# A change to a kernel

A Trainium2 kernel in raw Bass. Each change is traced through the code before it is run; then its result is given, and at the end why.

## The inputs

The reference program's inputs, by name, type and shape:

~~~text
x: float32 [2, 1024, 640]
ctx_768: float32 [2, 2048, 384]
L0_xattn_Wq: float32 [640, 640]
L0_xattn_Wk: float32 [384, 640]
L0_xattn_Wv: float32 [384, 640]
L0_xattn_Wq_ca: float32 [4, 640]
L0_xattn_Wk_ca: float32 [384, 640]
L0_xattn_Wv_ca: float32 [384, 640]
L0_xattn_Wout: float32 [640, 640]
L0_xattn_b_out: float32 [640]
~~~

## The kernel

This version passes the check below. Parts that the changes do not touch are left out, as marked.

~~~python
from contextlib import ExitStack
import concourse.bass as bass
from concourse import mybir
import numpy as np
F32 = mybir.dt.float32
F32R = mybir.dt.float32r
ALU = mybir.AluOpType
ACT = mybir.ActivationFunctionType
AX = mybir.AxisListType.X
P = 128
B, SQ, HID = 2, 1024, 640
SKV, CD, NT = 2048, 384, 4
SK = SKV - NT
NH = 8
D = HID // NH
SCALE = float(D) ** -0.5
MC, KC = HID // P, CD // P
HT = NH * NT
K3 = 3 * HT
CH = 512
HALF = HID // 2
KT = SKV // P
LASTK = SK - (KT - 1) * P
ST = SQ // P
G = B * NH
DA = D + 1
# ... lines 27 to 34 stand in the diff
PIECES = (2, 3, 2, 3, 3, 2, 3, 3, 2, 3, 3, 3)
POOL_T = (4,)
SPLIT_AT = 1
def gather_index():
    return np.linspace(0, CD - 1, SQ).astype(np.int64)
def products(a, b):
    return ((a[0], b[0]), (a[0], b[1]), (a[1], b[0]))
class Scope:
    def __init__(self, nc, stack):
        self.nc, self.stack = nc, stack
    def sb(self, name, shape, dt=F32):
        return self.stack.enter_context(self.nc.sbuf_tensor(name, shape, dt))
    def place_before(self, name, shape, dt=F32):
        with self.nc.sbuf_tensor(name, shape, dt) as t:
            return t
    def psum(self, name, shape, dt=F32):
        return self.stack.enter_context(self.nc.psum_tensor(name, shape, dt))
# ... lines 52 to 58 stand in the diff
        self.kb = [sb("kb0", [P, SKV], F32R)]
        self.qb = [sb("qb0", [P, SQ], F32R)]
        self.v_f = sb("v_f", [P, 1, KT * D])
        self.v_s = [self.split_values(s, 0)]
        self.one = sb("one", [P, 1])
        self.mpart = sb("mpart", [P, 2, ST, SKV // CH])
        self.mtop = sb("mtop", [P, 2, ST])
        self.mneg = sb("mneg", [P, 2, ST], F32R)
        self.mx_ps = None
        self.qk_in = [sem(f"at_qk_in{p}") for p in range(2)]
        self.qkb_in = [sem(f"at_qkb_in{p}") for p in range(2)]
        self.neg_in = [sem(f"at_neg_in{p}") for p in range(2)]
        self.v_in, self.vh_done, self.v_split = sem("at_v_in"), sem("at_v_hi"), sem("at_v_split")
# ... lines 72 to 78 stand in the diff
        self.o_act = sem("at_o_act")
        self.den_in = [sem(f"at_den_in{p}") for p in range(2)]
        self.rden_done = [sem(f"at_rden{p}") for p in range(2)]
        self.rden_out, self.rbc_in, self.norm_done = sem("at_rden_out"), sem("at_rbc_in"), sem("at_norm")
        self.hs_out = [sem(f"at_hs_out{p}") for p in range(2)]
    @staticmethod
    def split_values(s, p):
        return s.sb(f"v_hi{p}", [P, KT, DA], F32R), s.sb(f"v_lo{p}", [P, KT, DA], F32R)
    def second(self, s):
# ... lines 88 to 94 stand in the diff
        pool.wait_ge(self.kb_ones, p + 1)
        pool.memset(self.v_s[p][0][:, :, D:DA].bitcast(F32), 1.0).then_inc(self.v_ones, 1)
        pool.memset(self.v_s[p][1][:, :, D:DA].bitcast(F32), 0.0).then_inc(self.v_ones, 1)
    def load_a(self, sp, scratch, i, p):
        r = lambda off, n: bass.ds((2 * i + p) * D + off, n)
        f = lambda x: x.bitcast(F32)
        for dst, src in (
            (f(self.qa[p][0:D, :]), scratch["qh"][r(0, D), :]),
            (f(self.qa[p][D:P, :]), scratch["qh"][r(0, LO_A), :]),
            (f(self.ka[p][0:D, :]), scratch["kh"][r(0, D), :]),
# ... lines 105 to 134 left out
    def score_piece(self, pe, i, p, k):
# ... lines 136 to 140 left out
        if k >= 2 or not isinstance(i, int) or i or p:
            pe.wait_ge(self.mx_done, n - 1)
        pe.matmul(self.mx_ps[k % 2][:, 0:w], self.qa[p][:, qt:SQ:ST], self.ka[p][:, c * CH:c * CH + w],
                  start=True, stop=True).then_inc(self.mx_full, 1)
    def max_piece(self, dve, i, p, k):
# ... lines 146 to 149 left out
        dve.tensor_reduce(self.mpart[:, p, qt, c:c + 1], self.mx_ps[k % 2][:, 0:w], AX, ALU.max
                          ).then_inc(self.mx_done, 1)
    def top(self, dve, i, p):
        g = 2 * i + p
        dve.wait_ge(self.mx_done, (g + 1) * MXN)
# ... lines 155 to 161 left out
    def spread(self, eng, scratch, i, p):
# ... lines 163 to 171 left out
        eng.dma_start(self.rbc[:, None, :], scratch["rden"][None, bass.ds(g, 1), :].to_broadcast([D, 1, SQ])
                      ).then_inc(self.rbc_in, 16)
    def normalise(self, pool, g, p):
        pool.wait_ge(self.rbc_in, g * 16 + 32)
        pool.tensor_tensor(self.o_raw[p][0:D, :], self.o_raw[p][0:D, :], self.rbc[:], ALU.mult
                           ).then_inc(self.norm_done, 1)
        pool.wait_ge(self.norm_done, g + 2)
    def put(self, eng, scratch, g, p):
        eng.wait_ge(self.norm_done, g + 2)
        eng.dma_start(scratch["hs"][bass.ds(g * D, D), :], self.o_raw[p][0:D, :]).then_inc(self.hs_out[p], 16)
# ... lines 182 to 198 stand in the diff
        u_all = kept["u"]
        ctx_in = [s.sem(f"pj_ctx_in{i}") for i in range(2)]
        ctx_hi, ctx_lo = s.sem("pj_ctx_hi"), s.sem("pj_ctx_lo")
        x_in, x_hi, x_lo = s.sem("pj_x_in"), s.sem("pj_x_hi"), s.sem("pj_x_lo")
        full, hi_done, done = s.sem("pj_full"), s.sem("pj_hi"), s.sem("pj_done")
        ring_out = [outer.sem(f"pj_ring_out{i}") for i in range(RING)]
        v_out = [outer.sem(f"pj_v_out{i}") for i in range(2)]
        w_in = [s.sem(f"pj_w_in{n}") for n in range(4)]
        ctx0_in, x0_in = s.sem("pj_ctx0_in"), s.sem("pj_x0_in")
        w_hi, w_lo = s.sem("pj_w_hi"), s.sem("pj_w_lo")
        ca_in, ca_hi, ca_lo = s.sem("pj_ca_in"), s.sem("pj_ca_hi"), s.sem("pj_ca_lo")
        top_done = s.sem("pj_top_done")
        flat = v_t[:].rearrange("p a h t d -> p (a h t d)")
        n_k = KC * HID
# ... lines 213 to 226 left out
        NJ = len(jobs)
# ... lines 228 to 230 left out
        last = {(kind, c): n for n, (kind, c, _) in enumerate(jobs)}
        last_m = last["m", 0]
# ... lines 233 to 237 left out
        assert NR % RING == 0
        ctxT = d["ctxT"].rearrange("b (m p) s -> p b m s", p=P)
        xT = d["xT"].rearrange("b (m p) s -> p b m s", p=P)
        with nc.Block() as block:
            @block.gpsimd
            def _(pool):
                pool.sem_inc(ctx_lo, 2)
                pool.sem_inc(x_lo, 1)
                pool.sem_inc(ca_lo, 1)
                pool.memset(u_all[K3:K3 + 1, :].bitcast(F32), 1.0).then_inc(kept["u_ones"], 1)
# ... lines 248 to 260 stand in the diff
                        if c == 1:
                            pool.wait_ge(w_lo, len(stages))
                            pool.wait_ge(ca_lo, b + 1)
                            pool.dma_start(ca_f[0:K3, None, 0:NH * CD], d["caBD"].rearrange("b k n -> k b n")
                                           [:, bass.ds(b, 1), :]).then_inc(ca_in, 16)
            @block.sync
            def _(sp):
                for n, (name, stage) in enumerate(stages):
                    sp.dma_start(stage, d[name].rearrange("(m p) n -> p m n", p=P)).then_inc(w_in[n], 16)
                    if name == "wk":
                        sp.dma_start(ctx_f[0][:], ctxT[:, 0:1, :, 0:CH]).then_inc(ctx0_in, 16)
                    if name == "wqca":
                        sp.dma_start(x_f[:], xT[:, 0:1, :, 0:CH]).then_inc(x0_in, 16)
# ... lines 274 to 288 stand in the diff
                            if kind == "q":
                                to = scratch["qh"], scratch["ql"]
                            at = (bass.ds(b * HID + m * P, P), slice(c * CH, (c + 1) * CH))
                            sp.wait_ge(hi_done, b * NSP + ns + 1)
                            sp.dma_start(to[0][at], hi[:].bitcast(F32)).then_inc(ring_out[nr % RING], 16)
                            sp.wait_ge(done, b * NJ + n + 1 + 8)
                            sp.dma_start(to[1][at], lo[:].bitcast(F32)).then_inc(ring_out[nr % RING], 16)
                            nr += 1
                        if kind in "kqu":
                            ns += 1
                        if kind == "v" and m == (3, 1):
                            sp.wait_ge(done, b * NJ + n + 1 + 8)
# ... lines 301 to 308 stand in the diff
                    act.sem_inc(ring_out[i], 32)
                def split_ctx(b, c):
                    if b or c:
                        act.wait_ge(ctx_in[c % 2], (b * (NS // 2) + c // 2 + c % 2) * 16)
                    else:
                        act.wait_ge(ctx0_in, 16)
                    act.wait_ge(full, b * NJ + read_ctx(c - 2))
                    act.activation(ctx_s[c % 2][0][:], ctx_f[c % 2][:, 0], ACT.Copy).then_inc(ctx_hi, 1)
                def split_x(b, q):
# ... lines 318 to 321 left out
                    act.wait_ge(full, b * NJ + read_x(q - 1))
                    act.activation(x_s[0][:], x_f[:, 0], ACT.Copy).then_inc(x_hi, 1)
                def split_ca(b):
                    act.wait_ge(ca_in, (b + 1) * 16)
                    act.wait_ge(full, b * NJ + NJ)
                    act.activation(ca[0:K3, :], ca_f[0:K3, 0:NH * CD], ACT.Copy).then_inc(ca_hi, 1)
                for n, (name, stage) in enumerate(stages):
                    act.wait_ge(w_in[n], 16)
                    act.activation(w[name][0][:], stage, ACT.Copy).then_inc(w_hi, 1)
# ... lines 331 to 334 left out
                for b in range(B):
# ... lines 336 to 339 left out
                    for n, (kind, c, m) in enumerate(jobs):
# ... lines 341 to 348 left out
                        act.wait_ge(full, b * NJ + n + 1 + NJ)
                        if kind == "u":
                            dst = u_all[0:K3, bass.ds(b * SQ + c * CH, CH)]
                            act.activation(dst, banks[n % 8][0:K3, :], ACT.Copy).then_inc(hi_done, 1)
                        else:
                            act.wait_ge(ring_out[nr % RING], (b * (NR // RING) + nr // RING + 1) * 32)
                            act.activation(ring[nr % RING][0][:], banks[n % 8][:], ACT.Copy).then_inc(hi_done, 1)
                            nr += 1
            @block.vector
            def _(dve):
# ... lines 359 to 364 left out
                def split_x(b, q):
                    dve.wait_ge(x_hi, b * NQ + q + 1)
                    hi, lo = x_s
                    dve.tensor_tensor(lo[:], x_f[:, 0], hi[:].bitcast(F32), ALU.subtract).then_inc(x_lo, 1)
                def split_ca(b):
                    dve.wait_ge(ca_hi, b + 1)
                    rows = slice(HT, 2 * HT)
                    dve.tensor_tensor(ca[rows, :], ca_f[rows, 0:NH * CD], ca[rows, :].bitcast(F32),
                                      ALU.subtract).then_inc(ca_lo, 1)
                def negate_top(b):
                    dve.wait_ge(done, b * NJ + last_m + 1 + 8)
                    dve.tensor_reduce(top[:], part[:], AX, ALU.max).then_inc(top_done, 1)
                    dve.wait_ge(top_done, b * 2 + 1)
                    dve.tensor_scalar(kept["ntop"][:, b, :], top[:], -1.0, None, ALU.mult).then_inc(top_done, 1)
                    dve.wait_ge(top_done, b * 2 + 2)
# ... lines 380 to 388 left out
                for b in range(B):
# ... lines 390 to 393 left out
                    for n, (kind, c, m) in enumerate(jobs):
# ... lines 395 to 401 left out
                        if kind == "m":
                            hc, u = m
                            dve.wait_ge(full, b * NJ + n + 1 + NJ)
# ... lines 405 to 408 left out
                        if kind == "v":
                            t, u = m
                            dve.wait_ge(full, b * NJ + n + 1 + NJ)
                            if t == 0 and u == 0:
                                dve.wait_ge(v_out[c % 2], (b * (NS // 2) + c // 2 + 1) * 16)
                            dve.tensor_copy(v_t[:, c % 2, u * 4:(u + 1) * 4, t, :],
                                            bank[:, 0:HALF].rearrange("p (h d) -> p h d", d=D)).then_inc(done, 1)
# ... lines 416 to 427 left out
            def _(pe):
                pe.sem_inc(done, 8)
                pe.sem_inc(full, NJ)
                for b in range(B):
                    for n, (kind, c, m) in enumerate(jobs):
# ... lines 433 to 437 left out
                        if kind == "q" and m == 0:
                            pe.wait_ge(x_lo, b * NQ + c + 1 + 1)
                        pe.wait_ge(done, b * NJ + n + 1)
                        if kind == "m":
                            hc, u = m
                            if (hc, u) == (0, 0):
                                pe.wait_ge(ca_lo, b + 2)
                                pe.wait_ge(done, b * NJ + last["u", NQ - 1] + 1 + 8)
                            at = hc // KC * CD + hc % KC
                            pe.matmul(bank[:], ca[0:K3, at:at + (P - 1) * KC + 1:KC],
                                      u_all[0:K3, bass.ds(b * SQ + u * CH, CH)], start=True, stop=True
                                      ).then_inc(full, 1)
                            continue
                        nk = {"k": KC, "v": KC, "q": MC, "u": MC}[kind]
                        mm = None
                        for k in range(nk):
# ... lines 454 to 468 left out
                            for i, (a, y) in enumerate(pairs):
                                mm = pe.matmul(to, a, y, start=k == 0 and i == 0, stop=k == nk - 1 and i == 2)
                        mm.then_inc(full, 1)
        def written(eng):
            for i in range(RING):
                eng.wait_ge(ring_out[i], 32 + B * NR // RING * 32)
            for i in range(2):
                eng.wait_ge(v_out[i], 16 + B * NS // 2 * 16)
        return written
def shift_tokens(sp, kept, ca, b):
    for h in range(NH):
        row = ca[K3:K3 + 1, h * CD:(h + 1) * CD].rearrange("o (p c) -> o p c", c=KC)
        sp.dma_start(row.bitcast(F32), kept["ntop"][:, b, h * KC:(h + 1) * KC].bitcast(F32)
                     ).then_inc(kept["ntop_in"][b], 16)
def tokens(nc, kept, heads_at, written, d, scratch):
    with ExitStack() as stack:
        s = Scope(nc, stack)
# ... lines 486 to 500 stand in the diff
        r2 = s.sb("r2", [P, B, KC * NH])
        p2 = s.sb("p2", [P, B, KC, HT])
        f_ps = [s.psum(f"f_ps{i}", [P, CH]) for i in range(2)]
        s_ps = [s.psum(f"s_ps{i}", [P, 2, CH]) for i in range(2)]
# ... lines 505 to 515 stand in the diff
        ntop_in = kept["ntop_in"]
        s_full, e_done, pv_done = s.sem("tk_s_full"), s.sem("tk_exp"), s.sem("tk_pv")
        raw_done, t_full = s.sem("tk_raw"), s.sem("tk_t_full")
        step = s.sem("tk_step")
        d2_done, e2_done, p2_done = s.sem("tk_d2"), s.sem("tk_e2"), s.sem("tk_p2")
        g_full, g_done = s.sem("tk_g_full"), s.sem("tk_g_done")
        idx = gather_index()
        spans = []
        for c in range(KC):
            q = np.flatnonzero(idx // P == c)
            lo, hi = int(q[0]), int(q[-1]) + 1
            cuts = [lo, CH, hi] if lo < CH < hi else [lo, hi]
            spans += [(c, a, z) for a, z in zip(cuts, cuts[1:])]
        order = (1, 0)
        heads = [(b, h) for b in order for h in range(NH)]
        rows = lambda a: a.rearrange("(m p) n -> p m n", p=P)
        at = heads_at
        at.mx_ps = f_ps
        def maxima(k):
            k -= MAX_FROM * pairs
            return [k] if 0 <= k < MXN else []
        with nc.Block() as block:
            @block.sync
            def _(sp):
                xv = d["x_ones"].rearrange("b (t p) (h d) -> b p t h d", p=P, d=DA)
# ... lines 541 to 550 stand in the diff
                written(sp)
                at.load_a(sp, scratch, 0, 0)
                values(0)
                sp.wait_ge(ca_lo, 1)
                sp.dma_start(onehot, d["onehot"]).then_inc(oh_in, 16)
                sp.wait_ge(at.kb_ones, 1)
                at.load_b(sp, scratch, 0, 0)
                at.load_a(sp, scratch, 0, 1)
                at.shift(sp, 0, 0)
            @block.gpsimd
            def _(pool):
                at.fill_ones(pool, 0)
                pool.memset(at.one[:], 1.0).then_inc(at.one_done, 1)
                pool.wait_ge(at.v_ones, 2)
                pool.wait_ge(at.one_done, 1)
                written(pool)
                at.split_v(pool, scratch, 0, 0)
            @block.scalar
            def _(act):
                def raw_out(n):
                    act.wait_ge(pv_done, (n + 1) * pairs)
# ... lines 572 to 577 stand in the diff
                        act.wait_ge(s_full, k + 1)
                        if k >= 3:
                            act.wait_ge(pv_done, k - 2)
                        act.activation(p1[k % 3][:], s_ps[k % 2][:, :, 0:CD], ACT.Exp,
                                       scale=SCALE).then_inc(e_done, 1)
# ... lines 583 to 600 stand in the diff
                def chained(ins):
                    steps[0] += 1
                    ins.then_inc(step, 1)
                    dve.wait_ge(step, steps[0])
                def fold(n):
                    b, h = heads[n]
                    dve.wait_ge(t_full, n + 1)
                    chained(dve.reciprocal(rden[:, n % 2, :], t_ps[n % 2][:, :, HT]))
                    for c in range(KC):
# ... lines 610 to 615 left out
                def center(b):
                    v = s2[:, b].rearrange("p c (h t) -> p (c h) t", t=NT)
                    chained(dve.tensor_reduce(t2[:, b, :], v, AX, ALU.max))
                    dve.tensor_tensor(v, v, t2[:, b, :, None].to_broadcast([P, KC * NH, NT]),
                                      ALU.subtract).then_inc(d2_done, 1)
                def weigh(i, b):
                    v = s2[:, b].rearrange("p c (h t) -> p (c h) t", t=NT)
                    dve.wait_ge(e2_done, i + 1)
                    chained(dve.tensor_reduce(t2[:, b, :], v, AX, ALU.add))
                    chained(dve.reciprocal(r2[:, b, :], t2[:, b, :]))
                    dve.tensor_tensor(p2[:, b].rearrange("p c (h t) -> p (c h) t", t=NT), v,
                                      r2[:, b, :, None].to_broadcast([P, KC * NH, NT]), ALU.mult).then_inc(p2_done, 1)
                for i in range(2):
# ... lines 629 to 635 stand in the diff
                        t = tok[i][:, :, None, b * NT:(b + 1) * NT].to_broadcast([P, MC, NH, NT])
                        own = mask[:, :, :, None].to_broadcast([P, MC, NH, NT])
                        dve.tensor_tensor(bd[i][:, :, b], t, own, ALU.mult).then_inc(bd_done, 1)
                dve.wait_ge(wk2_full, 1)
                dve.wait_ge(wk2_in, 16)
                for b in range(B):
                    dve.tensor_copy(kept["wk2"][0:D, b, :, 0:HT],
                                    f_ps[0][0:D, :].rearrange("p (h b n) -> p b h n", h=NH, b=B)[:, b]
                                    ).then_inc(wk2_done, 1)
                for k in range(len(heads) * pairs):
                    n, j = divmod(k, pairs)
                    if n == 4 and j == 0:
                        dve.wait_ge(ca_hi, 1)
                        r = slice(HT, 2 * HT)
                        dve.tensor_tensor(ca[0][r, :], ca_f[r, :], ca[0][r, :].bitcast(F32),
                                          ALU.subtract).then_inc(ca_lo, 1)
                    for m in maxima(k):
                        at.max_piece(dve, 0, 0, m)
                        if m == MXN - 1:
# ... lines 655 to 677 stand in the diff
                                               caT[:, c, :], start=c == 0, stop=c == KC - 1)
                        mm.then_inc(tok_full, 1)
                def fold_keys():
                    pe.wait_ge(wqT_in, 16)
                    pe.wait_ge(bd_done, 2 * B)
                    for h in range(NH):
                        for m in range(MC):
                            mm = pe.matmul(f_ps[0][0:D, h * B * HT:(h + 1) * B * HT], wqT[:, m, h * D:(h + 1) * D],
# ... lines 686 to 700 stand in the diff
                    if k % (NH * pairs) == 0:
                        pe.wait_ge(ntop_in[b], 16 * NH)
                        if b == 0:
                            pe.wait_ge(ca_lo, 1)
                    if k >= 2:
                        pe.wait_ge(e_done, k - 1)
                    for t in range(2):
                        st = 2 * j + t
                        mm = pe.matmul(s_ps[k % 2][:, t, 0:CD],
                                       kept["u"][0:K3 + 1, b * SQ + st * P:b * SQ + (st + 1) * P],
                                       ca[b][0:K3 + 1, h * CD:(h + 1) * CD], start=True, stop=True)
                    mm.then_inc(s_full, 1)
                def token_scores(n):
                    b, h = heads[n]
                    if n == 0:
                        pe.wait_ge(wk2_done, B)
                    pe.wait_ge(raw_done, n + 1)
                    for c in range(KC):
                        mm = pe.matmul(t_ps[n % 2][:, c, :], raw[n % 2][:, c * P:(c + 1) * P],
                                       kept["wk2"][:, b, h, :], start=True, stop=True)
                    mm.then_inc(t_full, 1)
                pe.wait_ge(kept["u_ones"], 1)
                total = len(heads) * pairs
                scores(0)
                for k in range(total):
                    n, j = divmod(k, pairs)
                    b, h = heads[n]
                    if k + 1 < total:
                        scores(k + 1)
                    if n == 0 or (b == 0 and h == 0):
                        pe.wait_ge(xn_in[b][j], 32)
                    pe.wait_ge(e_done, k + 1)
                    if j == 0 and n >= 2:
                        pe.wait_ge(raw_done, n - 1)
                        pe.wait_ge(step, 4 * (n - 1))
                    for t in range(2):
                        mm = pe.matmul(acc_ps[n % 2], xn[b][:, 2 * j + t, h, :], p1[k % 3][:, t, :],
                                       start=j == 0 and t == 0, stop=j == pairs - 1 and t == 1)
# ... lines 739 to 745 stand in the diff
                    if k == 5:
# ... lines 747 to 771 stand in the diff
        s_ps = [s.psum(f"at_s_ps{i}", [P, SQ]) for i in range(2)]
        o_ps = s.psum("at_o_ps", [DA, SQ])
        at.mx_ps = [s.psum(f"at_mx_ps{i}", [P, CH]) for i in range(2)]
        s_full, e_done, ph_done = s.sem("at_s_full"), s.sem("at_exp"), s.sem("at_ph")
# ... lines 776 to 778 left out
        wout_in, wout_hi, wout_lo = s.sem("at_wout_in"), s.sem("at_wout_hi"), s.sem("at_wout_lo")
# ... lines 780 to 797 left out
        with nc.Block() as block:
            @block.sync
            def _(sp):
# ... lines 801 to 803 left out
                def body(i, last):
# ... lines 805 to 810 left out
                    if not last:
                        at.shift(sp, i + 1, 0)
                        sp.wait_ge(s_full, (2 * i + 2) * KT)
                        at.load_a(sp, scratch, i + 1, 1)
                        at.load_b(sp, scratch, i + 1, 1)
# ... lines 816 to 822 stand in the diff
            @block.gpsimd
            def _(pool):
                def split_wout(k):
                    m, low = divmod(k, 2)
                    hi, lo = wout
                    if low:
                        pool.wait_ge(wout_hi, m + 1)
                        pool.tensor_tensor(lo[:, m, :], wout_f[:, m, :], hi[:, m, :].bitcast(F32),
                                           ALU.subtract).then_inc(wout_lo, 1)
                    else:
                        pool.wait_ge(wout_in, 16)
# ... lines 834 to 855 left out
                pool.memset(o_raw[1][0:D, :], 1.0).then_inc(o_ones, 1)
# ... lines 857 to 859 left out
                pool.wait_ge(wout_lo, MC)
            @block.scalar
            def _(act):
                def exp(i, j, before=None, between=lambda: None):
# ... lines 864 to 869 left out
                    act.activation(prob[j % PF][0:r, :], s_ps[j % 2][0:r, :], ACT.Exp, scale=SCALE
                                   ).then_inc(e_done, 1)
                    between()
                    act.wait_ge(e_done, n + 1)
                    act.wait_ge(pv_done, n + 1)
                    act.activation(ph[j % PB][0:r, :], prob[j % PF][0:r, :], ACT.Copy).then_inc(ph_done, 1)
                def take(i, p):
# ... lines 877 to 879 left out
                    act.activation(o_raw[p][:], o_ps[:], ACT.Copy).then_inc(at.o_act, 1)
# ... lines 881 to 923 left out
            def _(pe):
                def scores(i, j, between):
# ... lines 926 to 934 left out
                    for a, y, first in ((ka[p], qa[p], True), (kb[p], qb[p], False)):
                        rows = P if first else SHIFT + 1
                        for u in range(2):
                            mm = pe.matmul(s_ps[j % 2][0:r, u * CH:(u + 1) * CH], a[0:rows, t * P:t * P + r],
# ... lines 939 to 942 left out
                def values(i, j, between):
# ... lines 944 to 951 left out
                    for m, (a, y) in enumerate(((hi, ph), (lo, ph), (hi, pl))):
                        for u in range(2):
                            mm = pe.matmul(o_ps[:, u * CH:(u + 1) * CH], a[0:r, t, :],
# ... lines 955 to 981 left out
def output(nc, kept, at, wout, d, scratch, out):
    with ExitStack() as stack:
        s = Scope(nc, stack)
        bias = s.sb("o_bias", [P, HID])
        p2 = [s.sb(f"o_p2_{p}", [HT, P]) for p in range(2)]
# ... lines 987 to 996 left out
        xb, full = s.sem("o_xb"), s.sem("o_full")
# ... lines 998 to 1011 left out
        with nc.Block() as block:
            @block.sync
            def _(sp):
                def body(b, i, last):
                    for p in range(2):
# ... lines 1017 to 1023 left out
                        if isinstance(i, int) and b == 0 and p == 0:
                            sp.dma_start(bias[:], d["bias"].to_broadcast([P, HID])).then_inc(bias_in, 16)
# ... lines 1026 to 1038 left out
            def _(act):
                def split(b, i, p):
                    act.wait_ge(hs_in[p], (b * PAIRS + i + 1) * 16)
                    act.wait_ge(full, b * ST + 2 * i + p + 1)
                    act.activation(hs_s[p][0][:], hs_f[p][:], ACT.Copy).then_inc(hi, 1)
# ... lines 1044 to 1059 left out
            def _(dve):
# ... lines 1061 to 1064 left out
                def body(b, i, last):
                    for p in range(2):
# ... lines 1067 to 1071 left out
                        dve.wait_ge(full, n + 1 + C)
# ... lines 1073 to 1075 left out
                        dve.tensor_tensor(u(o_t[p][:]), ps[p][:, :, 0:HALF], u(x_t[p][:]), ALU.add).then_inc(done, 1)
# ... lines 1077 to 1081 left out
            def _(pe):
                def body(b, i, last):
                    for p in range(2):
# ... lines 1085 to 1093 left out
                        for u in range(2):
                            mm = pe.matmul(ps[p][:, u, 0:HALF], p2[p][:], kept["vw"][:, b, u * HALF:(u + 1) * HALF],
                                           start=False, stop=True)
                        mm.then_inc(full, 1)
                pe.sem_inc(full, C)
                pairs(pe, body)
def program(nc, d, out):
    dram = lambda name, shape: nc.dram_tensor(name, shape, F32, kind="Internal").ap()
    scratch = {
        "kh": dram("k_hi_d", [B * HID, SKV]), "kl": dram("k_lo_d", [B * HID, SKV]),
        "qh": dram("q_hi_d", [B * HID, SQ]), "ql": dram("q_lo_d", [B * HID, SQ]),
        "v": dram("v_d", [G, P, KT * D]), "hs": dram("heads_d", [B * HID, SQ]), "rden": dram("rden_d", [G, SQ]),
    }
    with ExitStack() as stack:
# ... lines 1108 to 1119 stand in the diff
        }
        wq_store = s.place_before("wq_store", [P, 2, MC, HID], F32R)
        wq_flat = s.sb("wq_place", [P, 2 * MC * HID])
        kept["ca1"] = s.place_before("ca1", [P, NH * CD], F32R)
        probs = s.sb("probs", [P, PF - 1, SQ])
        assert (PF - 1) * SQ == NH * CD
        kept["probs"] = [probs[:, i] for i in range(PF - 1)]
        x_flat = kept["x_f"][:].rearrange("p o m n -> p (o m n)")
        n_x, n_k, n_p = ST * NH * DA, KC * HID, 2 * CD
        n_c, n_m = KC * B * NT, MC * NH
        blocks = lambda a, m: a.rearrange("p (m n) -> p m n", m=m)
        kept["xn1"] = wq_flat[:, 0:n_x].rearrange("p (t h d) -> p t h d", t=ST, h=NH)
        kept["p1_0"] = blocks(wq_flat[:, n_x:n_x + n_p], 2)
# ... lines 1133 to 1146 stand in the diff
        output(nc, kept, at, wout, d, scratch, out.rearrange("b s n -> (b s) n"))
def layouts(x, ctx, Wq, Wk, Wv, Wq_ca, Wk_ca, Wv_ca, Wout, b_out):
    ca = ctx[:, SK:, :]
    wqca = np.zeros((NH, D, 3, NH, NT), Wq_ca.dtype)
    ca_bd = np.zeros((B, 3, NH, NT, NH, CD), ctx.dtype)
    for h in range(NH):
        for r in range(3):
            wqca[h, :, r, h, :] = Wq_ca[:, h * D:(h + 1) * D].T
            ca_bd[:, r, h, :, h, :] = ca
    mask = np.zeros((NH, D, NH), np.float32)
# ... lines 1157 to 1162 left out
    onehot = np.zeros((P, SQ), np.float32)
# ... lines 1164 to 1186 left out
~~~

## The check

Each version is built for the chip and then run in the instruction-level simulator with its race detector on. The run must end, and the outputs must be finite and agree with the reference within bounds. A version can fail by a data race, a semaphore race, a deadlock, NaN or inf, wrong values, a read of memory that it has not written, or a refusal by the build. The simulator fills memory that was never written with NaN and refuses most reads of bytes that still belong to an earlier tile.

## Change 1, to the kernel above

~~~diff
--- before.py
+++ after.py
@@ -27,8 +27,7 @@
 LO_A = P - D
 LO_B = D - LO_A
 SHIFT = D + LO_B
-VW_AT = (5, 6)
-MAX_FROM = 7
+MAX_FROM = 6
 PB = 4
 PF = 4
 MXN = ST * SKV // CH
@@ -52,7 +51,7 @@
     def sem(self, name):
         return self.stack.enter_context(self.nc.semaphore(name))
 class Heads:
-    def __init__(self, s, spare):
+    def __init__(self, s, spare, spare2):
         sb, sem = s.sb, s.sem
         self.ka = [sb(f"ka{p}", [P, SKV], F32R) for p in range(2)]
         self.qa = [sb(f"qa{p}", [P, SQ], F32R) for p in range(2)]
@@ -72,7 +71,7 @@
         self.one_done, self.kb_ones, self.v_ones = sem("at_one"), sem("at_kb_ones"), sem("at_v_ones")
         self.mx_full, self.mx_done = sem("at_mx_full"), sem("at_mx_done")
         self.mtop_done, self.neg_done = sem("at_mtop"), sem("at_neg")
-        self.o_raw = [None, spare[0:DA, 0:SQ]]
+        self.o_raw = [spare2[0:DA, 0:SQ], spare[0:DA, 0:SQ]]
         self.den = [None, sb("den1", [P, ST])]
         self.rden = [None, sb("rden1", [P, ST])]
         self.rbc = spare[0:D, SQ:2 * SQ]
@@ -88,7 +87,6 @@
         self.kb.append(s.sb("kb1", [P, SKV], F32R))
         self.qb.append(s.sb("qb1", [P, SQ], F32R))
         self.v_s.append(self.split_values(s, 1))
-        self.o_raw[0] = s.sb("o_raw0", [DA, SQ])
         self.den[0], self.rden[0] = s.sb("den0", [P, ST]), s.sb("rden0", [P, ST])
     def fill_ones(self, pool, p):
         pool.memset(self.kb[p][3 * 32:SHIFT + 1, :].bitcast(F32), 1.0).then_inc(self.kb_ones, 1)
@@ -182,17 +180,17 @@
 def project(nc, outer, kept, w, d, scratch):
     NS = SKV // CH
     NQ = SQ // CH
-    RING = 3
+    RING = 5
     with ExitStack() as stack:
         s = Scope(nc, stack)
         ctx_f = [s.sb(f"ctx_f{i}", [P, 1, KC, CH]) for i in range(2)]
         ctx_s = [(s.sb(f"ctx_hi{i}", [P, KC, CH], F32R), s.sb(f"ctx_lo{i}", [P, KC, CH], F32R)) for i in range(2)]
         x_f = kept["x_f"]
-        ca_f = s.sb("pj_ca_f", [P, MC * HID])
+        ca_f = kept["ca_f"]
         ca = kept["ca1"]
         part = s.sb("pj_part", [P, NH * KC, 2])
         top = s.sb("pj_top", [P, NH * KC])
-        x_s = (s.sb("x_hi", [P, MC, CH], F32R), s.sb("x_lo", [P, MC, CH], F32R))
+        x_s = (kept["x_hi"], s.sb("x_lo", [P, MC, CH], F32R))
         ring = [(s.sb(f"out_hi{i}", [P, CH], F32R), s.sb(f"out_lo{i}", [P, CH], F32R)) for i in range(RING)]
         v_t = s.sb("v_t", [P, 2, NH, CH // P, D])
         banks = [s.psum(f"bank{i}", [P, CH]) for i in range(8)]
@@ -248,13 +246,15 @@
                 for b in range(B):
                     for c in range(NS):
                         if b == 0 and c == 1:
-                            pool.wait_ge(ctx0_in, 16)
+                            pool.wait_ge(w_in[3], 16)
                         pool.wait_ge(ctx_lo, b * NS + c + 1)
                         if b or c:
                             pool.dma_start(ctx_f[c % 2][:], ctxT[:, b:b + 1, :, c * CH:(c + 1) * CH]
                                            ).then_inc(ctx_in[c % 2], 16)
                         if c < NQ and (b or c):
                             q = c
+                            if b == 0:
+                                pool.wait_ge(full, last["v", 0] + 1 + NJ)
                             pool.wait_ge(x_lo, b * NQ + q + 1)
                             pool.dma_start(x_f[:], xT[:, bass.ds(b, 1), :, q * CH:(q + 1) * CH]
                                            ).then_inc(x_in, 16)
@@ -274,15 +274,20 @@
                 for b in range(B):
                     nr = ns = 0
                     for n, (kind, c, m) in enumerate(jobs):
+                        if b == B - 1 and n == last_m + 2:
+                            sp.wait_ge(top_done, 2 * B)
+                            shift_tokens(sp, kept, ca, b)
                         if (b, kind, c, m) == (B - 1, "k", NQ, 0):
                             sp.wait_ge(full, b * NJ + read_x(NQ - 1))
                             sp.wait_ge(x_lo, B * NQ + 1)
                             for t in range(ST):
                                 sp.dma_start(kept["xn1"][:, t], d["x_ones"].rearrange("b (t p) (h d) -> b p t h d", p=P, d=DA)
                                              [1, :, t]).then_inc(kept["xn1_in"][t // 2], 16)
-                            for name in ("wkca", "caT", "mask"):
-                                sp.dma_start(kept[name][:], d[name].rearrange("(m p) n -> p m n", p=P)
+                            for name in ("wkca", "caT", "mask", "wvca"):
+                                sp.dma_start(kept[name], d[name].rearrange("(m p) n -> p m n", p=P)
                                              ).then_inc(kept["small_in"], 16)
+                            sp.wait_ge(ca_lo, B + 1)
+                            sp.dma_start(kept["ca_f"][0:K3, 0:NH * CD], d["caBD"][0]).then_inc(kept["ca0_in"], 16)
                         if kind in "kq":
                             hi, lo = ring[nr % RING]
                             to = scratch["kh"], scratch["kl"]
@@ -301,8 +306,6 @@
                             sp.dma_start(scratch["v"][bass.ds(b * NH, NH), :, c * 4 * D:(c + 1) * 4 * D]
                                          .rearrange("h p n -> p h n"),
                                          v_t[:, c % 2].rearrange("p h t d -> p h (t d)")).then_inc(v_out[c % 2], 16)
-                sp.wait_ge(top_done, 2 * B)
-                shift_tokens(sp, kept, ca, B - 1)
             @block.scalar
             def _(act):
                 for i in range(RING):
@@ -486,15 +489,15 @@
         wqT = s.sb("wqT", [P, MC, HID])
         wout = wqT
         wkca, caT, mask = kept["wkca"], kept["caT"], kept["mask"]
-        wvca = s.sb("wvca", [P, KC, HID])
+        wvca = kept["wvca"]
         tok = [s.sb(f"tok{i}", [P, MC, B * NT]) for i in range(2)]
         bd = [s.sb(f"bd{i}", [P, MC, B, NH, NT]) for i in range(2)]
-        ca_f = s.sb("ca_f", [P, NH * CD])
+        ca_f = kept["ca_f"][:, 0:NH * CD]
         ca = [s.sb("ca0", [P, NH * CD], F32R), kept["ca1"]]
         xn = [s.sb("xn0", [P, ST, NH, DA]), kept["xn1"]]
         onehot = ca_f[:, 0:SQ]
         p1 = [kept["p1_0"]] + [s.sb(f"p1_{i}", [P, 2, CD]) for i in (1, 2)]
-        raw = [kept["raw0"], s.sb("raw1", [DA, CD])]
+        raw = kept["raw"]
         rden = s.sb("tk_rden", [P, 2, KC])
         s2 = s.sb("s2", [P, B, KC, HT])
         t2 = s.sb("t2", [P, B, KC * NH])
@@ -505,11 +508,11 @@
         acc_t = [s.psum(f"acc_t_ps{i}", [P, CH]) for i in range(2)]
         acc_ps = [a[0:DA, 0:CD] for a in acc_t]
         t_ps = [a[:, CD:CD + KC * (HT + 2)].rearrange("p (c n) -> p c n", c=KC) for a in acc_t]
-        wvca_in, wqT_in, wout_in = s.sem("tk_wvca_in"), s.sem("tk_wqT_in"), s.sem("tk_wout_in")
+        wqT_in, wout_in = s.sem("tk_wqT_in"), s.sem("tk_wout_in")
         tok_full, tok_done, bd_done = s.sem("tk_tok_full"), s.sem("tk_tok"), s.sem("tk_bd")
         wk2_in, wk2_full, wk2_done = s.sem("tk_wk2_in"), s.sem("tk_wk2_full"), s.sem("tk_wk2")
         vw_full, vw_done = s.sem("tk_vw_full"), s.sem("tk_vw")
-        ca_in, ca_hi, ca_lo = s.sem("tk_ca_in"), s.sem("tk_ca_hi"), s.sem("tk_ca_lo")
+        ca_hi, ca_lo = s.sem("tk_ca_hi"), s.sem("tk_ca_lo")
         pairs = ST // 2
         xn_in = [[s.sem(f"tk_xn_in{j}") for j in range(pairs)], kept["xn1_in"]]
         oh_in = s.sem("tk_onehot_in")
@@ -541,10 +544,8 @@
                 def values(b):
                     for t in range(ST):
                         sp.dma_start(xn[b][:, t], xv[b, :, t]).then_inc(xn_in[b][t // 2], 16)
-                sp.dma_start(wvca[:], rows(d["wvca"])).then_inc(wvca_in, 16)
                 sp.dma_start(kept["wk2"][:], d["wk2_frame"]).then_inc(wk2_in, 16)
                 sp.dma_start(wqT[:], rows(d["wqT"])).then_inc(wqT_in, 16)
-                sp.dma_start(ca_f[0:K3, :], d["caBD"][0]).then_inc(ca_in, 16)
                 shift_tokens(sp, kept, ca[0], 0)
                 sp.wait_ge(wk2_full, 1)
                 sp.dma_start(wout[:], rows(d["wout"])).then_inc(wout_in, 16)
@@ -572,6 +573,20 @@
                     if n >= 2:
                         act.wait_ge(t_full, n - 1)
                     act.activation(raw[n % 2][:], acc_ps[n % 2], ACT.Copy).then_inc(raw_done, 1)
+                def exp2(i):
+                    b = order[i]
+                    act.wait_ge(d2_done, i + 1)
+                    act.activation(s2[:, b], s2[:, b], ACT.Exp, scale=SCALE).then_inc(e2_done, 1)
+                def vw_out(k):
+                    b, u = divmod(k, 2)
+                    act.wait_ge(vw_full, k + 1)
+                    act.activation(kept["vw"][:, b, u * HALF:(u + 1) * HALF], f_ps[u][0:HT, 0:HALF],
+                                   ACT.Copy).then_inc(vw_done, 1)
+                def copy_gathered(i):
+                    b = order[i]
+                    act.wait_ge(g_full, i + 1)
+                    act.activation(kept["p2g"][:, b, :], s_ps[b][0:HT].rearrange("p u n -> p (u n)"),
+                                   ACT.Copy).then_inc(g_done, 1)
                 for n, (b, h) in enumerate(heads):
                     for j in range(pairs):
                         k = n * pairs + j
@@ -583,18 +598,19 @@
                         if j == 1 and n:
                             raw_out(n - 1)
                     if n == 3:
-                        act.wait_ge(ca_in, 16)
+                        act.wait_ge(kept["ca0_in"], 16)
                         act.activation(ca[0][0:K3, :], ca_f[0:K3, :], ACT.Copy).then_inc(ca_hi, 1)
-                    if n in VW_AT:
-                        i = VW_AT.index(n)
-                        act.wait_ge(vw_full, i + 1)
-                        for u in range(2):
-                            act.activation(kept["vw"][:, i, u * HALF:(u + 1) * HALF], f_ps[u][0:HT, 0:HALF],
-                                           ACT.Copy).then_inc(vw_done, 1)
+                    if n == NH:
+                        exp2(0)
                 raw_out(len(heads) - 1)
-                for i, b in enumerate(order):
-                    act.wait_ge(d2_done, i + 1)
-                    act.activation(s2[:, b], s2[:, b], ACT.Exp, scale=SCALE).then_inc(e2_done, 1)
+                vw_out(0)
+                copy_gathered(0)
+                vw_out(1)
+                exp2(1)
+                vw_out(2)
+                vw_out(3)
+                copy_gathered(1)
+                act.wait_ge(g_done, B)
             @block.vector
             def _(dve):
                 steps = [0]
@@ -629,7 +645,7 @@
                     dve.wait_ge(tok_full, i + 1)
                     dve.tensor_copy(tok[i][:], f_ps[i][:, 0:MC * B * NT].rearrange("p (m t) -> p m t", m=MC)
                                     ).then_inc(tok_done, 1)
-                dve.wait_ge(kept["small_in"], 48)
+                dve.wait_ge(kept["small_in"], 64)
                 dve.wait_ge(tok_done, 2)
                 for i in range(2):
                     for b in range(B):
@@ -655,23 +671,18 @@
                             at.top(dve, 0, 0)
                     if n and j == 1:
                         fold(n - 1)
+                        if n == NH:
+                            center(order[0])
+                        if n == NH + 1:
+                            weigh(0, order[0])
                 fold(len(heads) - 1)
-                for b in order:
-                    center(b)
-                for i, b in enumerate(order):
-                    weigh(i, b)
-                for i, b in enumerate(order):
-                    dve.wait_ge(g_full, i + 1)
-                    dve.tensor_copy(kept["p2g"][:, b, :], s_ps[b][0:HT].rearrange("p u n -> p (u n)")
-                                    ).then_inc(g_done, 1)
-                dve.wait_ge(g_done, B)
+                center(order[1])
+                weigh(1, order[1])
             @block.tensor
             def _(pe):
                 def fold_tokens():
-                    pe.wait_ge(kept["small_in"], 48)
+                    pe.wait_ge(kept["small_in"], 64)
                     for i, wt in enumerate((wkca, wvca)):
-                        if i:
-                            pe.wait_ge(wvca_in, 16)
                         for m in range(MC):
                             for c in range(KC):
                                 mm = pe.matmul(f_ps[i][:, m * B * NT:(m + 1) * B * NT], wt[:, c, m * P:(m + 1) * P],
@@ -686,15 +697,22 @@
                                            bd[0][:, m].rearrange("p b h t -> p (b h t)"),
                                            start=m == 0, stop=m == MC - 1)
                     mm.then_inc(wk2_full, 1)
-                def fold_values(b):
+                def fold_values(b, u):
                     pe.wait_ge(wout_in, 16)
                     if b:
-                        pe.wait_ge(vw_done, 2 * b)
-                    for u in range(2):
-                        for m in range(MC):
-                            mm = pe.matmul(f_ps[u][0:HT, 0:HALF], bd[1][:, m, b].rearrange("p h t -> p (h t)"),
-                                           wout[:, m, u * HALF:(u + 1) * HALF], start=m == 0, stop=m == MC - 1)
+                        pe.wait_ge(vw_done, u + 1)
+                    for m in range(MC):
+                        mm = pe.matmul(f_ps[u][0:HT, 0:HALF], bd[1][:, m, b].rearrange("p h t -> p (h t)"),
+                                       wout[:, m, u * HALF:(u + 1) * HALF], start=m == 0, stop=m == MC - 1)
                     mm.then_inc(vw_full, 1)
+                def gather(i):
+                    b = order[i]
+                    pe.wait_ge(p2_done, i + 1)
+                    pe.wait_ge(e_done, total - 1 + (b == (total - 1) % 2))
+                    for c, a, z in spans:
+                        mm = pe.matmul(s_ps[b][0:HT, a // CH, a % CH:a % CH + z - a], p2[:, b, c, :],
+                                       onehot[:, a:z], start=True, stop=True)
+                    mm.then_inc(g_full, 1)
                 def scores(k):
                     n, j = divmod(k, pairs)
                     b, h = heads[n]
@@ -739,7 +757,7 @@
                     mm.then_inc(pv_done, 1)
                     for m in maxima(k):
                         if m == 0:
-                            pe.wait_ge(vw_done, 2 * B)
+                            pe.wait_ge(wk2_done, B)
                         at.score_piece(pe, 0, 0, m)
                     if k == 3:
                         fold_tokens()
@@ -747,25 +765,21 @@
                         fold_keys()
                     if j == 1 and n:
                         token_scores(n - 1)
-                    if j == 0 and n in VW_AT:
-                        i = VW_AT.index(n)
-                        if i == 0:
-                            pe.wait_ge(wk2_done, B)
-                        fold_values(i)
+                pe.wait_ge(oh_in, 16)
+                pe.wait_ge(at.mx_done, MXN)
+                fold_values(0, 0)
                 token_scores(len(heads) - 1)
-                pe.wait_ge(oh_in, 16)
-                for i, b in enumerate(order):
-                    pe.wait_ge(p2_done, i + 1)
-                    for c, a, z in spans:
-                        mm = pe.matmul(s_ps[b][0:HT, a // CH, a % CH:a % CH + z - a], p2[:, b, c, :],
-                                       onehot[:, a:z], start=True, stop=True)
-                    mm.then_inc(g_full, 1)
+                gather(0)
+                fold_values(0, 1)
+                fold_values(1, 0)
+                fold_values(1, 1)
+                gather(1)
 def attend(nc, kept, at, wout, d, scratch):
     with ExitStack() as stack:
         s = Scope(nc, stack)
         at.second(s)
         ka, kb, qa, qb, v_s, o_raw = at.ka, at.kb, at.qa, at.qb, at.v_s, at.o_raw
-        wout_f = s.sb("wout_f", [P, MC, HID])
+        wout_f = kept["ca_f"][:].rearrange("p (m n) -> p m n", m=MC)
         prob = kept["probs"] + [s.sb("prob_last", [P, SQ])]
         ph = [s.sb(f"prob_hi{i}", [P, SQ], F32R) for i in range(PB)]
         pl = [s.sb(f"prob_lo{i}", [P, SQ], F32R) for i in range(PB)]
@@ -816,7 +830,7 @@
                         finish(i, 1)
                 sp.wait_ge(at.kb_ones, 2)
                 at.load_b(sp, scratch, 0, 1)
-                sp.dma_start(wout_f[:], d["wout"].rearrange("(m p) n -> p m n", p=P)).then_inc(wout_in, 16)
+                sp.dma_start(wout_f, d["wout"].rearrange("(m p) n -> p m n", p=P)).then_inc(wout_in, 16)
                 both(sp, body)
                 sp.wait_ge(at.hs_out[0], 16 + 16 * G // 2)
                 sp.wait_ge(at.hs_out[1], 16 + 16 * (G // 2 - 1))
@@ -1108,12 +1122,11 @@
         s = Scope(nc, stack)
         kept = {
             "u": s.sb("u", [3 * HT + 1, B * SQ], F32R),
-            "wk2": s.sb("wk2", [DA, B, NH, HT + 2]),
-            "vw": s.sb("vw", [HT, B, HID]),
-            "p2g": s.sb("p2g", [HT, B, SQ]),
             "u_ones": s.sem("u_ones"),
             "x_f": s.sb("x_f", [P, 1, MC, CH]),
+            "ca_f": s.sb("ca_f", [P, MC * HID]),
             "small_in": s.sem("small_in"),
+            "ca0_in": s.sem("ca0_in"),
             "xn1_in": [s.sem(f"xn1_in{j}") for j in range(ST // 2)],
             "ntop_in": [s.sem(f"ntop_in{b}") for b in range(B)],
             "ntop": s.sb("ntop", [P, B, NH * KC], F32R),
@@ -1133,14 +1146,24 @@
         kept["wkca"] = blocks(x_flat[:, 0:n_k], KC)
         kept["caT"] = blocks(x_flat[:, n_k:n_k + n_c], KC)
         kept["mask"] = blocks(x_flat[:, n_k + n_c:n_k + n_c + n_m], MC)
-        kept["raw0"] = x_flat[0:DA, n_k + n_c + n_m:n_k + n_c + n_m + CD]
+        kept["x_hi"] = s.place_before("x_hi", [P, MC, CH], F32R)
+        x_hi_flat = s.sb("x_hi_place", [P, MC * CH])
+        kept["wvca"] = blocks(x_hi_flat[:, 0:n_k], KC)
+        raw1 = x_hi_flat[0:DA, n_k:n_k + CD]
+        raw0 = x_flat[0:DA, n_k + n_c + n_m:n_k + n_c + n_m + CD]
+        kept["raw"] = [raw0, raw1]
         with ExitStack() as inner:
             ws = Scope(nc, inner)
             pair = lambda n, k, c: (ws.sb(f"{n}_hi", [P, k, c], F32R), ws.sb(f"{n}_lo", [P, k, c], F32R))
             w = {"wq": (wq_store[:, 0], wq_store[:, 1]), "wk": pair("wk", KC, HID), "wv": pair("wv", KC, HID),
                  "wqca": pair("wqca", MC, K3)}
             written = project(nc, s, kept, w, d, scratch)
-        at = Heads(s, x_flat)
+        kept |= {
+            "wk2": s.sb("wk2", [DA, B, NH, HT + 2]),
+            "vw": s.sb("vw", [HT, B, HID]),
+            "p2g": s.sb("p2g", [HT, B, SQ]),
+        }
+        at = Heads(s, x_flat, x_hi_flat)
         tokens(nc, kept, at, written, d, scratch)
         wout = w["wq"]
         attend(nc, kept, at, wout, d, scratch)
~~~

### Trace

1. Hunks in order.
- `MAX_FROM` 7 to 6, `VW_AT` removed; `Heads` takes `spare2`, and `o_raw[0]` becomes a view of it.
- `project`: `RING` 3 to 5; `ca_f` and `x_hi` come from `kept`.
- Pool: waits `w_in[3]`, plus a new `full` wait before the second x load.
- SP: `shift_tokens` moves to job `last_m + 2`; `wvca` joins `small_in`; caBD[0] is loaded early under `ca0_in`.
- `tokens`: `wvca`, `ca_f`, `raw` are views. `exp2`, `vw_out`, `copy_gathered` go on ACT; `center`/`weigh` of the first batch move into the DVE loop; PE gets `fold_values(b, u)` and `gather`.
- `attend`: `wout_f` is a view of `ca_f`.
- `program`: `wk2`, `vw`, `p2g` are allocated after `project`.

2. Ring. NR is 4·5 k jobs plus 2·5 q jobs = 30, and 30 % 5 = 0, so `assert NR % RING == 0` holds. Each slot gets 32 per use and an initial 32 from the loop over `RING`. `written` waits 32 + 2·6·32. Counts agree.

3. Space in bytes per partition. Common: u 8192, x_f 10240, ca_f 12800, ntop 192, wq 25600, ca1 12288, x_hi 10240 = 79552.
- `project`: weights 34560, ctx 36864, part/top 288, x_lo 10240, ring 20480, v_t 20480: 202464.
- `tokens`: wk2/vw/p2g 15488, Heads about 52832, locals about 56800: about 204672.
- `attend`: 79552 + 15488 + 52832 + 22720 + 36864 = 207456.

The limit that the Trainium skill (SBUF) gives after the descriptor scratch is about 208 KiB, 212992. All fit.

4. Early loads over `x_hi` and `ca_f`. Does wvca land on live `x_hi`? SP waits `full, b * NJ + read_x(NQ - 1)` and `x_lo, B * NQ + 1`; the first is the form that lets ACT overwrite `x_s`, the second covers the DVE read. caBD waits `ca_lo, B + 1` = 3: one initial plus two splits, the last read of `ca_f`. `small_in` gets 4·16 = 64 and both readers wait 64. ACT waits `ca0_in` 16. `onehot` overwrites `ca_f` only after `ca_lo`. The positions of `split_ca(1)` and `negate_top` among the jobs are left out, as is the job list, so whether SP can stall there, and whether `last_m + 2` is below NJ, cannot be settled.

5. Pool's new wait `full, last["v", 0] + 1 + NJ`: v jobs of chunk 0 read no x, and Pool issues the ctx load of chunk 1 before this wait, so this blocks nothing unless q of chunk 1 precedes them in the omitted list.

6. Reuse of `project`'s memory while stores fly. By a stack layout the ring is about 161504 to 181984 and v_t to 202464. wqT ends near 160672, below the ring. `bd` (160992 to 163552) crosses ring slot 0, `ca0` lies in the ring, and `p1_1` lies in v_t. DVE and ACT write these without calling `written`. In the old layout `p1_1` also lay over v_t, but `bd` and `ca0` did not touch the ring. The old `ntop_in` DMA was last on the SP queue; the Trainium skill (DMA) says completion is not FIFO per issuing engine, so its place alone gave no guarantee either. What the end of a `Block` drains is not shown. This stays a suspicion.

7. Views in `tokens`. `raw1` takes columns 1920 to 2303 of 2560, after wvca's 0 to 1919. `o_raw[0]` overlaps wvca but is written only in `attend`. These bytes are disjoint in time.

8. Maxima. Pieces run at k = 24 to 55. At k = 24 PE waits `wk2_done, B`; `f_ps` was last read by the wk2 copies and, earlier on DVE, the tok copies. `fold_values` comes after `at.mx_done, MXN`. No conflict on `f_ps`.

9. Mid-loop softmax. DVE runs fold(7) then center at k = 33. ACT runs `exp2(0)` after k = 35 and waits `d2_done` 1. DVE waits `e2_done` in weigh at k = 37. `center` needs PE and ACT only up to k = 33, so no cycle.

10. The `step` semaphore. `chained` increments it for every chained DVE instruction. PE uses it as a fold counter: `if j == 0 and n >= 2:` … `pe.wait_ge(step, 4 * (n - 1))`. With one reciprocal and KC = 3 further links, four per fold (the inner lines are left out, but the passing constant 4 agrees), the wait means folds 0 to n−2 are finished. Formerly center and weigh came after all folds. Now:
- folds 0 to 7: 1 to 32;
- center(1): 33;
- fold(8) at k = 37: 34, 35, 36, 37;
- weigh(0): two links, 38 and 39;
- fold(9) at k = 41: 40 to 43; fold(10): 44 to 47.

At n = 9 PE waits 32, correct. At n = 10 it waits 36, reached after the third link of fold(8). At n = 11 it waits 40, reached after the first link of fold(9). n = 12 waits 44, the first link of fold(10); the slip lasts to n = 15.

11. What does that wait protect? `acc_ps[n % 2]` is columns 0 to 383 and `t_ps[n % 2]` columns 384 to 485 of the same `acc_t` tile, one 2 KiB bank. At n = 10 PE writes `acc_ps[0]` while fold(8) may still read `t_ps[0]`. The Trainium skill (PSUM) states that a TensorE write and a VectorE read in one bank and quadrant collide even at disjoint columns.

12. Does another wait order them? `raw_done, n - 1` and `e_done, k + 1` come from ACT, whose `raw_out` waits `t_full`, not the fold. `score_piece` at k = 39 needs, by `mx_done, n - 1`, at most the maximum of k = 37, which DVE issues before fold(8) in the same trip. The piece at k = 40 comes after the PV matmul. `exp2(0)` depends on center, before fold(8). Nothing orders the remaining fold links. The `t_ps` data themselves stay safe: `token_scores(10)` at k = 45 follows the wait for 40, beyond 37. So the hazard is the shared bank.

13. Tail. `gather(0)` uses `s_ps[1]` and waits `e_done` 64; `gather(1)` uses `s_ps[0]` and waits 63, whose last reader is k = 62. `fold_values(1, u)` waits `vw_done, u + 1`, matching ACT's order. ACT does `exp2(1)` before `vw_out(2)`, and PE does not need `p2_done` 2 until after `fold_values(1, 1)`. It completes.

14. Weighing. The bank conflict at n = 10 to 15 follows from printed counts: extra increments satisfy the fold wait early. The ring overlap is a second possible race, and the job-position deadlock rests on unseen lines. The real distance of about three exps may hide the bank conflict if only simultaneous access counts. The forecast is a data race on the `acc_t` bank.

Verdict before the run: it fails with a data race (chance of passing: 33 in 100).

### Result

The version read memory that it had not written, or went out of bounds.

~~~text
RuntimeError: Attempt to read data for sbuf tensor v_t (id: 41) accessed memory that's potentially conflicting with
  - p1_1 (line 45, 
~~~

## Trying a fix

Step 6 found it: the cut message names `v_t` (id 41) read against `p1_1` (line 45). Moving `shift_tokens` to `last_m + 2` set it off. The writers ACT and DVE and the SP row load of `ca0` get `written`. Step 10's shifted `step` count is mended too.

~~~diff
--- before.py
+++ after.py
@@ -547,8 +547,8 @@
                 sp.dma_start(kept["wk2"][:], d["wk2_frame"]).then_inc(wk2_in, 16)
                 sp.dma_start(wqT[:], rows(d["wqT"])).then_inc(wqT_in, 16)
+                written(sp)
                 shift_tokens(sp, kept, ca[0], 0)
                 sp.wait_ge(wk2_full, 1)
                 sp.dma_start(wout[:], rows(d["wout"])).then_inc(wout_in, 16)
-                written(sp)
                 at.load_a(sp, scratch, 0, 0)
                 values(0)
@@ -588,4 +588,5 @@
                     act.activation(kept["p2g"][:, b, :], s_ps[b][0:HT].rearrange("p u n -> p (u n)"),
                                    ACT.Copy).then_inc(g_done, 1)
+                written(act)
                 for n, (b, h) in enumerate(heads):
                     for j in range(pairs):
@@ -646,4 +647,5 @@
                     dve.tensor_copy(tok[i][:], f_ps[i][:, 0:MC * B * NT].rearrange("p (m t) -> p m t", m=MC)
                                     ).then_inc(tok_done, 1)
+                written(dve)
                 dve.wait_ge(kept["small_in"], 64)
                 dve.wait_ge(tok_done, 2)
@@ -751,5 +753,5 @@
                     if j == 0 and n >= 2:
                         pe.wait_ge(raw_done, n - 1)
-                        pe.wait_ge(step, 4 * (n - 1))
+                        pe.wait_ge(step, 4 * (n - 1) + (n > NH + 1) + 2 * (n > NH + 2))
                     for t in range(2):
                         mm = pe.matmul(acc_ps[n % 2], xn[b][:, 2 * j + t, h, :], p1[k % 3][:, t, :],
~~~

`written` waits for every ring and `v_t` store, so `p1_1`, `p1_2`, `bd` and `ca0` are written only afterwards; the stores depend on nothing in `tokens`, so no cycle arises. PE now waits for `step` 37 at n = 10 and 43 at n = 11, which matches folds 8 and 9 if each fold has four links. No space is added. The main risk is another fault in the early loads or the left-out lines. Chance of passing: 77 in 100.

The patched version passed the check.

The run passes, so the message is gone. The added waits cure the fault rather than quiet it: no `tokens` write can now meet a store in flight. They give up overlap, since ACT also waits before `p1_0`, which lies over no store, and DVE waits for all slots though `bd` crosses only one. The `step` hunk was not tested alone, and its four links per fold rest on left-out lines. The patched version was not run on a chip.

## Why change 1 failed

The rule that decides the case: bytes that a DMA has still to read must not be written as part of another tile. The message reports this for a read of `v_t` against `p1_1`. The reads here are SP's stores to `scratch["v"]`. The half of the store buffer for odd `c` spans 192224 to 202464, which chunk 3, the last, uses. ACT's tile `p1[k % 3]` at k = 1 spans 196576 to 199648, inside that half, and ACT waited on no `v_out`. For k = 0 and 1, PE's `scores` waits only for `ntop_in[b]`, after a wait for `u_ones`.

Before the change `shift_tokens` stood after every store on SP, so `ntop_in` could not fill before the stores were issued. That ordered completion too: by the Trainium skill (DMA) each engine's increment lands only after its earlier writes, and both the stores and these DMAs, with 128 rows outermost, use all 16 engines. Which stores the new position at `last_m + 2` precedes depends on the job list, which is left out; nothing makes ACT wait for a store that it precedes to complete. The same tile also lay at 193504 to 196576, in the even half.

A chip could be harmed: nothing in the failing version's printed code orders the write after the DMA read, so stored values could become results of `ACT.Exp` (not run).

The trace in hindsight. Step 6 had the overlap and the missing wait, then left both as a suspicion because the old layout overlapped too and the old `ntop_in` DMA "gave no guarantee either". That is wrong: PE's `scores` waited for the full count of the old `ntop_in` DMAs, which stood behind every store on the same queue and used all 16 engines, and so showed the stores complete; the diff shows that position removed. Step 6 also did not compare halves: the old tile fell in the old even half (189280 to 199520), the new one in the new odd half.

Step 14 kept only "The ring overlap", dropped `v_t`, and ranked the bank conflict first, although the tile over `v_t` is written at k = 1 and the bank hazard starts at n = 10.

The bank fault of steps 10 to 12 recounts correctly, but the failing run stopped on the `v_t` read and did not report it. The patched version waits for the recounted values, so no run shows whether the check would have reported that fault.

To carry over. When a DMA that later engines wait for is moved earlier on its queue, list the buffers whose reuse its old position held back, and recompute which bytes of each a later tile now covers. Each such reuse by a compute engine of bytes that an SP DMA reads needs a wait that shows that DMA complete: for its own full count, or for the full count of a later DMA of the same queue that uses all its engines; its place on the queue alone does not show it.
